# A change to a kernel

A Trainium2 kernel in raw Bass. Each change is traced through the code before it is run; then its result is given, and at the end why.

## The kernel

This version passes the check below. Parts that the changes do not touch are left out, as marked.

~~~python
from contextlib import ExitStack
import concourse.bass as bass
from concourse import mybir
F32 = mybir.dt.float32
F16 = mybir.dt.float16
BF16 = mybir.dt.bfloat16
U8 = mybir.dt.uint8
ALU = mybir.AluOpType
ACT = mybir.ActivationFunctionType
AX = mybir.AxisListType
# ... lines 11 to 16 stand in the diff
EPS = 1e-5
CLIP = 1e-5
QMAX = 127.0
MASKED = 1e30
LOWEST = -1e28
def gated_xattn_ffn(nc, x, ctx, mask, g_x, g_f, w1, b1, ln_g, ln_b, w2, b2, out):
    B, S, D = x.shape
    F = w1.shape[0]
    assert S == P and ctx.shape[1] == P and B % GT == 0 and D == 2 * P and F % P == 0
    NG = B // GT
    DC = D // P
    FC = F // P
    HALF = F // 2
    SCALE = float(D) ** -0.5
# ... lines 31 to 33 left out
    with ExitStack() as stack:
        def sb(name, shape, dt=F32):
            return stack.enter_context(nc.sbuf_tensor(name, shape, dt))
        def bank(name, shape, dt=F32):
            return stack.enter_context(nc.psum_tensor(name, shape, dt))
        def sem(name):
            return stack.enter_context(nc.semaphore(name))
        ident = sb("ident", [P, P])
        ident16 = sb("ident16", [P, P], F16)
        identb = sb("identb", [P, P], BF16)
        ones = sb("ones", [P, P])
        ones_row = sb("ones_row", [1, P], BF16)
# ... lines 46 to 49 left out
        nscale_g = sb("nscale_g", [P, GT])
        over_f = sb("over_f", [P, GT])
        mask_u8 = sb("mask_u8", [1, B * P], U8)
        mask_row = sb("mask_row", [1, B * P], BF16)
        gates = sb("gates", [P, 2])
        tg = sb("tg", [P, 2])
        w1_in = sb("w1_in", [P, FC, D])
        w2_in = sb("w2_in", [P, DC, F])
        w1_q = sb("w1_q", [P, FC, D], BF16)
        w2_q = sb("w2_q", [P, DC, F], BF16)
        w1T = sb("w1T", [P, DC, F], BF16)
        w2T = sb("w2T", [P, FC, D], BF16)
        absum8 = sb("absum8", [P, 2, FC])
        absum = sb("absum", [P, 2])
        wmean = sb("wmean", [P, 2])
        winv = sb("winv", [P, 2])
        unit1 = sb("unit1", [P, 1])
        unit2 = sb("unit2", [P, 1])
# ... lines 68 to 73 stand in the diff
        b2_in = sb("b2_in", [P, D])
        b2g = sb("b2g", [P, D])
        x_in = sb("x_in", [P, GT, D])
        ctx_in = sb("ctx_in", [P, GT, D])
# ... lines 78 to 83 stand in the diff
        nrs = sb("nrs", [P, GT])
        xcT = sb("xcT", [P, GT, 4, P])
# ... lines 86 to 93 left out
        x1 = sb("x1", [P, GT, D])
        m_st = sb("m_st", [P, GT, 6])
        m_mv = sb("m_mv", [P, GT, 2])
        x1_c = sb("x1_c", [P, GT, D])
# ... lines 98 to 109 left out
        a1 = sb("a1", [P, GT])
        inv_a1 = sb("inv_a1", [P, GT])
        q1 = sb("q1", [P, GT, D], F16)
        qT = sb("qT", [P, GT, DC, P], BF16)
# ... lines 114 to 116 left out
        rT = sb("rT", [KB, GT, P], BF16)
        h_s = sb("h_s", [P, GT, F])
        h_g = sb("h_g", [P, GT, F])
        h_y = sb("h_y", [P, GT, F])
        sum_h = sb("sum_h", [P, GT])
        nmu = sb("nmu", [P, GT])
        sum_v = sb("sum_v", [P, GT])
# ... lines 124 to 126 left out
        sum_y = sb("sum_y", [P, GT])
# ... lines 128 to 133 left out
        rc2 = sb("rc2", [P, GT])
        c2 = sb("c2", [P, GT])
# ... lines 136 to 155 stand in the diff
        s_const, s_ident = sem("s_const"), sem("s_ident")
        s_maskrow, s_b1 = sem("s_maskrow"), sem("s_b1")
        s_b1rows = sem("s_b1rows")
# ... lines 159 to 165 stand in the diff
            ("s_tp", "s_xcT", "s_sc", "s_smax", "s_nb", "s_exp"))
        s_pt, s_probsT, s_pv, s_den, s_x1 = (sem(s) for s in ("s_pt", "s_probsT", "s_pv", "s_den", "s_x1"))
        s_mst, s_mmv, s_x1c, s_amax1 = (sem(s) for s in ("s_mst", "s_mmv", "s_x1c", "s_amax1"))
        s_pool1, s_f1, s_k1, s_a1, s_inv = (sem(s) for s in ("s_pool1", "s_f1", "s_k1", "s_a1", "s_inv"))
        s_q1, s_q1t, s_qT, s_rp, s_rpart, s_rt, s_rT = (sem(s) for s in
            ("s_q1", "s_q1t", "s_qT", "s_rp", "s_rpart", "s_rt", "s_rT"))
        s_z, s_silu, s_res = sem("s_z"), sem("s_silu"), sem("s_res")
        s_gelu, s_nmu, s_sv, s_t, s_y, s_sy, s_amax2 = (sem(s) for s in
            ("s_gelu", "s_nmu", "s_sv", "s_t", "s_y", "s_sy", "s_amax2"))
        s_vh, s_rstdh, s_ms2, s_rrms2, s_k2, s_c2 = (sem(s) for s in
            ("s_vh", "s_rstdh", "s_ms2", "s_rrms2", "s_k2", "s_c2"))
        s_q2, s_q2t, s_q2T, s_o, s_out, st_out = (sem(s) for s in
            ("s_q2", "s_q2t", "s_q2T", "s_o", "s_out", "st_out"))
# ... lines 179 to 184 stand in the diff
                if not (isinstance(n, int) and n == 0):
                    sp.wait_ge(s_x1, n * GT)
                sp.dma_start(x_in[:, :, :], x_g[bass.ds(n, 1)].rearrange("o s t d -> (o s) t d")).then_inc(ld_x, 16)
                sp.dma_start(ctx_in[:, :, :], ctx_g[bass.ds(n, 1)].rearrange("o m t d -> (o m) t d")).then_inc(ld_ctx, 16)
            def store(n):
# ... lines 190 to 205 stand in the diff
            pool.memset(ident[:, :], 0.0).then_inc(s_const, 1)
            pool.memset(ident16[:, :], 0.0).then_inc(s_const, 1)
            pool.memset(identb[:, :], 0.0).then_inc(s_const, 1)
            pool.wait_ge(s_const, 3)
            for m in (ident, ident16, identb):
                pool.affine_select(out=m[:, :], in_=m[:, :], compare_op=ALU.not_equal, fill=1.0, base=0,
                                   pattern=[[-1, P]], channel_multiplier=1).then_inc(s_ident, 1)
# ... lines 213 to 225 stand in the diff
                pool.wait_ge(s_ve, n + 1)
                pool.tensor_tensor(rstd[:, :], ve[:, :], power_g[:, :], ALU.pow).then_inc(s_rstd, 1)
# ... lines 228 to 236 stand in the diff
                pool.wait_ge(s_pool1, n * steps + 2)
                pool.tensor_tensor(rr1[:, :], rstd1[:, :], rstd1[:, :], ALU.mult).then_inc(s_pool1, 1)
                pool.wait_ge(s_pool1, n * steps + 3)
                pool.tensor_tensor(ms1[:, :], rr1[:, :], m_mv[:, :, 1], ALU.mult).then_inc(s_pool1, 1)
                pool.wait_ge(s_pool1, n * steps + 4)
# ... lines 242 to 246 left out
            def inverse_parts(n):
                steps = 4
# ... lines 249 to 254 left out
                pool.tensor_tensor(r_part[:, :, 3:6], bcast(r_rest1[:, :], PARTS), bcast(zero_g[:, :], PARTS),
                                   ALU.add).then_inc(s_rp, 1)
                pool.wait_ge(s_rp, n * steps + 3)
                pool.tensor_tensor(r_rest2[:, :], r_rest1[:, :], r_part[:, :, 3], ALU.subtract).then_inc(s_rp, 1)
                pool.wait_ge(s_rp, n * steps + 4)
# ... lines 260 to 271 stand in the diff
                pool.wait_ge(s_vh, n * 2 + 1)
                pool.tensor_tensor(ve_h2[:, :], ve_h[:, :], eps_g[:, :], ALU.add).then_inc(s_vh, 1)
                pool.wait_ge(s_vh, n * 2 + 2)
                pool.tensor_tensor(rstd_h[:, :], ve_h2[:, :], power_g[:, :], ALU.pow).then_inc(s_rstdh, 1)
            def powers_y(n):
                pool.wait_ge(s_sy, (n + 1) * GT)
                pool.tensor_tensor(ms2[:, :], sum_y[:, :], over_f[:, :], ALU.mult).then_inc(s_ms2, 1)
                pool.wait_ge(s_ms2, n * 2 + 1)
# ... lines 280 to 298 stand in the diff
            act.dma_start(gates[:, 1:2], g_f.rearrange("(a n) -> a n", a=1).partition_broadcast(P)).then_inc(ld_gates, 16)
            act.dma_start(mask_u8[:, :], mask.rearrange("b m -> (b m)").rearrange("(a n) -> a n", a=1)).then_inc(ld_mask, 16)
            act.dma_start(b1_in[:, :], b1.rearrange("(k p) -> k p", p=P)).then_inc(ld_b1, 16)
            act.dma_start(b2_in[:, :], b2.rearrange("(a n) -> a n", a=1).partition_broadcast(P)).then_inc(ld_small, 16)
            act.dma_start(lng[:, :], ln_g.rearrange("(a n) -> a n", a=1).partition_broadcast(P)).then_inc(ld_small, 16)
# ... lines 304 to 405 stand in the diff
            def quantised(n):
                for t in range(GT):
                    pe.wait_ge(s_q1, n * GT + t + 1)
                    for c in range(DC):
                        last = pe.transpose(ps_q[:, t, c, :], q1[:, t, c * P:(c + 1) * P], ident16[:, :])
                last.then_inc(s_q1t, 1)
                pe.wait_ge(s_rpart, n + 1)
# ... lines 413 to 463 stand in the diff
                dve.wait_ge(ld_x, 16 * (n + 1))
                for t in range(GT):
                    last = dve.bn_stats(x_st[:, t, :], x_in[:, t, :])
                last.then_inc(s_xst, 1)
                dve.wait_ge(s_xst, n + 1).then_inc(gate_xs, 1)
# ... lines 469 to 478 stand in the diff
                dve.wait_ge(s_rs, n + 1)
                dve.wait_ge(s_smax, n + 1)
                dve.scalar_tensor_tensor(out=nbias[:, :], in0=smax[:, :], scalar=LOWEST, in1=nrs[:, :],
                                         op0=ALU.max, op1=ALU.mult).then_inc(s_nb, 1)
            def gate(n):
                dve.wait_ge(s_exp, (n + 1) * GT)
                dve.tensor_scalar(den1[:, :], den[:, :], 0.5, None, ALU.max).then_inc(s_den, 1)
                dve.wait_ge(s_den, n * 3 + 1)
                dve.reciprocal(rden[:, :], den1[:, :]).then_inc(s_den, 1)
                dve.wait_ge(s_den, n * 3 + 2)
                dve.tensor_scalar(rgate[:, :], rden[:, :], tg[:, 0:1], None, ALU.mult).then_inc(s_den, 1)
            def attended(n):
# ... lines 491 to 498 left out
                for t in range(GT):
                    last = dve.bn_stats(m_st[:, t, :], x1[:, t, :])
                last.then_inc(s_mst, 1)
                dve.wait_ge(s_mst, n + 1).then_inc(gate_ms, 1)
# ... lines 503 to 512 stand in the diff
                dve.wait_ge(s_f1, n + 1)
                dve.wait_ge(s_amax1, n + 1)
                dve.tensor_tensor(nm1[:, :], amax1[:, :], f1[:, :], ALU.mult).then_inc(s_k1, 1)
                dve.wait_ge(s_k1, n * 3 + 1)
# ... lines 517 to 522 stand in the diff
                                         op0=ALU.mult, op1=ALU.mult).then_inc(s_a1, 1)
                dve.wait_ge(s_a1, n * 2 + 1)
                dve.reciprocal(inv_a1[:, :], a1[:, :]).then_inc(s_inv, 1)
            def quantise1(n):
                dve.wait_ge(s_a1, n * 2 + 2)
                for t in range(GT):
                    dve.tensor_scalar(q1[:, t, :], x1_c[:, t, :], c1[:, t:t + 1], MAGIC, ALU.mult, ALU.add).then_inc(s_q1, 1)
            def copy1(n):
                dve.wait_ge(s_q1t, n + 1)
                dve.tensor_scalar(qT[:, :, :, :].rearrange("p t c s -> p (t c s)"),
                                  ps_q.rearrange("p t c s -> p (t c s)"), MAGIC, None, ALU.subtract)\
                   .then_inc(s_qT, 1)
                dve.wait_ge(s_rt, n + 1)
                dve.tensor_copy(rT[:, :, :], ps_r[0:KB, :, :]).then_inc(s_rT, 1)
            def mean(n):
                dve.wait_ge(s_gelu, (n + 1) * GT)
                dve.tensor_scalar(nmu[:, :], sum_h[:, :], -1.0 / F, None, ALU.mult).then_inc(s_nmu, 1)
            def norm(n, t):
                dve.wait_ge(s_nmu, n + 1)
                dve.scalar_tensor_tensor(out=h_y[:, t, :], in0=h_g[:, t, :], scalar=nmu[:, t:t + 1], in1=lng[:, :],
                                         op0=ALU.add, op1=ALU.mult).then_inc(s_t, 1)
            def norm2(n, t):
                dve.wait_ge(s_rstdh, n + 1)
                dve.wait_ge(s_t, n * GT + t + 1)
                dve.scalar_tensor_tensor(out=h_y[:, t, :], in0=h_y[:, t, :], scalar=rstd_h[:, t:t + 1], in1=lnb[:, :],
                                         op0=ALU.mult, op1=ALU.add).then_inc(s_y, 1)
            def row_max2(n, t):
                dve.wait_ge(s_y, n * GT + t + 1)
                dve.tensor_reduce(amax2[:, t:t + 1], h_y[:, t, :], AX.X, ALU.max, apply_absolute_value=True)\
                   .then_inc(s_amax2, 1)
# ... lines 553 to 564 left out
            def quantise2(n, t):
                dve.wait_ge(s_c2, n * 2 + 2)
                dve.tensor_scalar(q2[:, t, :], h_y[:, t, :], c2[:, t:t + 1], MAGIC, ALU.mult, ALU.add).then_inc(s_q2, 1)
            def copy2(n, t):
                dve.wait_ge(s_q2t, n * GT + t + 1)
# ... lines 570 to 681 stand in the diff
    import numpy as _np
# ... lines 683 to 696 left out
~~~

## The check

Each version is built for the chip and then run in the instruction-level simulator with its race detector on. The run must end, and the outputs must be finite and agree with the reference within bounds. A version can fail by a data race, a semaphore race, a deadlock, NaN or inf, wrong values, a read of memory that it has not written, or a refusal by the build. The simulator fills memory that was never written with NaN and refuses most reads of bytes that still belong to an earlier tile. The race detector takes semaphore waits and drains, with what follows from them, as order. Queue order serves between TensorE's matmuls and transposes, except in the row-tile case below; on another engine it does not order a compute instruction's write after an earlier compute instruction's read, whatever the distance. It also counts as data races, when nothing orders them, two engines on one PSUM bank and 32-partition quadrant, reads included; two matmuls from different row tiles of one tiling mode into one bank and quadrant; and two Pool instructions in which different Q7 cores both read or both write the same 16 partitions, the cores being counted from each operand's start partition. A wait on an engine's compute instruction covers its earlier compute instructions. Most reads of SBUF or PSUM bytes last written under another tensor's name are refused, padding included.

## Change 1, to the kernel above

~~~diff
--- before.py
+++ after.py
@@ -11,6 +11,7 @@
 P = 128
 GT = 4
 PARTS = 3
+ZB = 3
 KB = 16
 MAGIC = 1536.0
 ROUND32 = 1.5 * 2.0 ** 23
@@ -68,6 +69,7 @@
         b1_in = sb("b1_in", [FC, P])
         b1_rest = sb("b1_rest", [FC, 2, P])
         b1_part = sb("b1_part", [FC, PARTS, P], BF16)
+        round_c = sb("round_c", [P, 1])
         b1_rows = sb("b1_rows", [KB, F], BF16)
         lng = sb("lng", [P, F])
         lnb = sb("lnb", [P, F])
@@ -78,6 +80,9 @@
         x_st = sb("x_st", [P, GT, 6])
         x_mv = sb("x_mv", [P, GT, 2])
         x_c = sb("x_c", [P, GT, D])
+        minus_g = sb("minus_g", [P, GT])
+        x_nm = sb("x_nm", [P, GT])
+        m_nm = sb("m_nm", [P, GT])
         ve = sb("ve", [P, GT])
         rstd = sb("rstd", [P, GT])
         rs = sb("rs", [P, GT])
@@ -136,20 +141,19 @@
         a2 = sb("a2", [P, GT])
         q2 = sb("q2", [P, GT, F], F16)
         q2T = sb("q2T", [P, 2, FC, P], BF16)
-        res = sb("res", [P, GT, D])
-        ps_a = bank("ps_a", [P, 4, 512])
-        ps_tr = ps_a
-        ps_s = ps_a[:, 2, :].rearrange("p (t m) -> p t m", t=GT)
-        ps_pt = ps_a[:, 3, :].rearrange("p (t s) -> p t s", t=GT)
-        ps_v = ps_a[:, 0:2, :].rearrange("p b (t d) -> p (b t) d", t=2)
-        ps_z = ps_a[:, :, :].rearrange("p (z h) f -> p z (h f)", z=2)
-        ps_q = ps_a[:, 2, :].bitcast(F16).rearrange("p (t c s) -> p t c s", t=GT, c=DC)
-        ps_r = ps_a[:, 3, 0:GT * P // 2].bitcast(BF16).rearrange("p (t s) -> p t s", t=GT)
-        ps_q2 = bank("ps_q2", [P, 2, FC, P], F16)
-        ps_o = bank("ps_o", [P, 2, 512])
-        ps_w = ps_a[:, 0:2, :].rearrange("p b f -> p (b f)").bitcast(BF16)
-        ps_w2 = ps_a[:, 2:4, :].rearrange("p b f -> p (b f)").bitcast(BF16)
-        ps_m = ps_o[:, 0, 0:2]
+        res = sb("res", [P, B, D])
+        ps_z = bank("ps_z", [P, ZB, HALF])
+        ps_q2 = bank("ps_q2", [P, FC, P], F16)
+        ps_o = bank("ps_o", [P, 512])
+        ps_f = bank("ps_f", [P, 3, 512])
+        ps_s = ps_f[:, 2, :].rearrange("p (t m) -> p t m", t=GT)
+        ps_pt = ps_f[:, 0, :].rearrange("p (t s) -> p t s", t=GT)
+        ps_v = ps_f[:, 1:3, :].rearrange("p b (t d) -> p (b t) d", t=2)
+        ps_q = ps_f[:, 0, :].bitcast(F16).rearrange("p (t c s) -> p t c s", t=GT, c=DC)
+        ps_r = ps_f[:, 1, 0:GT * P // 2].bitcast(BF16).rearrange("p (t s) -> p t s", t=GT)
+        ps_w = ps_z[:, 0:2, :].rearrange("p b f -> p (b f)").bitcast(BF16)
+        ps_w2 = (ps_z[:, 2, :].bitcast(BF16), ps_q2[:, :, :].rearrange("p k s -> p (k s)").bitcast(BF16))
+        ps_m = ps_o[:, 0:2]
         ld_small, ld_mask, ld_b1, ld_gates, ld_rows = (sem(s) for s in
             ("ld_small", "ld_mask", "ld_b1", "ld_gates", "ld_rows"))
         ld_w1, ld_w2, ld_x, ld_ctx = sem("ld_w1"), sem("ld_w2"), sem("ld_x"), sem("ld_ctx")
@@ -159,7 +163,9 @@
         s_wa, s_wsum, s_wmean, s_wr, s_wq = (sem(s) for s in ("s_wa", "s_wsum", "s_wmean", "s_wr", "s_wq"))
         s_wt, s_wT = sem("s_wt"), sem("s_wT")
         s_tanh, s_b2g = sem("s_tanh"), sem("s_b2g")
-        gate_xs, gate_ms = sem("gate_xs"), sem("gate_ms")
+        gate_xs, gate_ms, gate_xc, gate_x1c = sem("gate_xs"), sem("gate_ms"), sem("gate_xc"), sem("gate_x1c")
+        s_nmx, s_nm1 = sem("s_nmx"), sem("s_nm1")
+        s_wabs2, s_wround, s_wunit, s_b1part = sem("s_wabs2"), sem("s_wround"), sem("s_wunit"), sem("s_b1part")
         s_xst, s_xmv, s_xc, s_ve, s_rstd, s_rs = (sem(s) for s in
             ("s_xst", "s_xmv", "s_xc", "s_ve", "s_rstd", "s_rs"))
         s_tp, s_xcT, s_sc, s_smax, s_nb, s_exp = (sem(s) for s in
@@ -179,6 +185,15 @@
         block = stack.enter_context(nc.Block())
         def bcast(ap, n):
             return ap.unsqueeze(2).broadcast_to([P, GT, n])
+        def schedule(eng, step):
+            step(0, True, False, False)
+            step(1, True, True, False)
+            with eng.Fori(2, NG) as n:
+                step(n, True, True, True)
+            step(NG, False, True, True)
+            step(NG + 1, False, False, True)
+        def dyn(tile, at, size=1):
+            return tile[:, at:at + size] if isinstance(at, int) else tile[:, bass.ds(at, size)]
         @block.sync
         def _(sp):
             def load(n):
@@ -190,16 +205,17 @@
                 for h in range(2):
                     sp.wait_ge(s_out, n * GT + 2 * h + 2)
                     sp.dma_start(out_g[bass.ds(n, 1), h].rearrange("o s t d -> (o s) t d"),
-                                 res[:, 2 * h:2 * h + 2, :]).then_inc(st_out, 16)
+                                 dyn(res, n * GT + 2 * h, 2)).then_inc(st_out, 16)
             load(0)
             sp.dma_start(w1_in[:, :, :], w1.rearrange("(k p) d -> p k d", p=P)).then_inc(ld_w1, 16)
             sp.dma_start(w2_in[:, :, :], w2.rearrange("(k p) i -> p k i", p=P)).then_inc(ld_w2, 16)
             load(1)
-            with sp.Fori(1, NG - 1) as n:
+            load(2)
+            with sp.Fori(2, NG - 1) as n:
+                store(n - 2)
                 load(n + 1)
-                store(n - 1)
-            store(NG - 2)
-            store(NG - 1)
+            for n in range(NG - 3, NG):
+                store(n)
             sp.wait_ge(st_out, 16 * 2 * NG)
         @block.gpsimd
         def _(pool):
@@ -213,13 +229,35 @@
             pool.memset(ones[:, :], 1.0).then_inc(s_const, 1)
             pool.memset(ones_row[:, :], 1.0).then_inc(s_const, 1)
             for tile, value in ((zero_g, 0.0), (eps_g, EPS), (power_g, -0.5), (scale_g, SCALE),
-                                (nscale_g, -SCALE), (over_f, 1.0 / F)):
+                                (nscale_g, -SCALE), (over_f, 1.0 / F), (minus_g, -1.0)):
                 pool.memset(tile[:, :], value).then_inc(s_const, 1)
             pool.memset(r_part[:, :, :], 0.0).then_inc(s_const, 1)
-            pool.wait_ge(s_const, 12)
-            pool.wait_ge(s_tanh, 1)
-            pool.wait_ge(ld_small, 16 * 3)
-            pool.tensor_scalar(b2g[:, :], b2_in[:, :], tg[:, 1:2], 0.0, ALU.mult, ALU.add).then_inc(s_b2g, 1)
+            pool.memset(b1_rows[:, :], 0.0).then_inc(s_const, 1)
+            pool.wait_ge(s_const, 14)
+            def masks():
+                pool.wait_ge(ld_mask, 16)
+                pool.tensor_scalar(mask_row[:, :], mask_u8[:, :], -1.0, MASKED, ALU.add, ALU.mult).then_inc(s_maskrow, 1)
+            def bias_parts():
+                pool.wait_ge(ld_b1, 16)
+                pool.tensor_copy(b1_part[:, 0, :], b1_in[:, :]).then_inc(s_b1, 1)
+                pool.wait_ge(s_b1, 1)
+                pool.tensor_tensor(b1_rest[:, 0, :], b1_in[:, :], b1_part[:, 0, :], ALU.subtract).then_inc(s_b1, 1)
+                pool.wait_ge(s_b1, 2)
+                pool.tensor_copy(b1_part[:, 1, :], b1_rest[:, 0, :]).then_inc(s_b1, 1)
+                pool.wait_ge(s_b1, 3)
+                pool.tensor_tensor(b1_rest[:, 1, :], b1_rest[:, 0, :], b1_part[:, 1, :], ALU.subtract).then_inc(s_b1, 1)
+                pool.wait_ge(s_b1, 4)
+                pool.tensor_copy(b1_part[:, 2, :], b1_rest[:, 1, :]).then_inc(s_b1part, 1)
+                pool.wait_ge(s_tanh, 1)
+                pool.wait_ge(ld_small, 16 * 3)
+                pool.tensor_scalar(b2g[:, :], b2_in[:, :], tg[:, 1:2], 0.0, ALU.mult, ALU.add).then_inc(s_b2g, 1)
+            def centre_x(n):
+                pool.wait_ge(s_xmv, n + 1)
+                pool.tensor_tensor(x_nm[:, :], x_mv[:, :, 0], minus_g[:, :], ALU.mult).then_inc(s_nmx, 1)
+                pool.wait_ge(s_nmx, n + 1).then_inc(gate_xc, 1)
+                for t in range(GT):
+                    pool.tensor_scalar(x_c[:, t, :], x_in[:, t, :], x_nm[:, t:t + 1], 1.0, ALU.add, ALU.mult)\
+                        .then_inc(s_xc, 1)
             def powers_x(n):
                 pool.wait_ge(s_xmv, n + 1)
                 pool.tensor_tensor(ve[:, :], x_mv[:, :, 1], eps_g[:, :], ALU.add).then_inc(s_ve, 1)
@@ -228,9 +266,16 @@
                 pool.wait_ge(s_rstd, n + 1)
                 pool.tensor_tensor(rs[:, :], rstd[:, :], scale_g[:, :], ALU.mult)
                 pool.tensor_tensor(nrs[:, :], rstd[:, :], nscale_g[:, :], ALU.mult).then_inc(s_rs, 1)
+            def centre_x1(n):
+                pool.wait_ge(s_mmv, n + 1)
+                pool.tensor_tensor(m_nm[:, :], m_mv[:, :, 0], minus_g[:, :], ALU.mult).then_inc(s_nm1, 1)
+                pool.wait_ge(s_nm1, n + 1).then_inc(gate_x1c, 1)
+                for t in range(GT):
+                    pool.tensor_scalar(x1_c[:, t, :], x1[:, t, :], m_nm[:, t:t + 1], 1.0, ALU.add, ALU.mult)\
+                        .then_inc(s_x1c, 1)
             def powers_x1(n):
+                steps = 6
                 pool.wait_ge(s_mmv, n + 1)
-                steps = 6
                 pool.tensor_tensor(ve1[:, :], m_mv[:, :, 1], eps_g[:, :], ALU.add).then_inc(s_pool1, 1)
                 pool.wait_ge(s_pool1, n * steps + 1)
                 pool.tensor_tensor(rstd1[:, :], ve1[:, :], power_g[:, :], ALU.pow).then_inc(s_pool1, 1)
@@ -260,12 +305,9 @@
                 pool.tensor_tensor(r_part[:, :, 6:9], bcast(r_rest2[:, :], PARTS), bcast(zero_g[:, :], PARTS),
                                    ALU.add).then_inc(s_rpart, 1)
             def residual(n):
-                if not (isinstance(n, int) and n == 0):
-                    pool.wait_ge(st_out, 16 * 2 * n)
-                else:
-                    pool.wait_ge(s_b2g, 1)
-                for t in range(GT):
-                    pool.tensor_tensor(res[:, t, :], x1[:, t, :], b2g[:, :], ALU.add).then_inc(s_res, 1)
+                for t in range(GT):
+                    pool.tensor_tensor(dyn(res, n * GT + t), x1[:, t:t + 1, :], b2g[:, :].unsqueeze(1), ALU.add)\
+                        .then_inc(s_res, 1)
             def powers_h(n):
                 pool.wait_ge(s_sv, (n + 1) * GT)
                 pool.tensor_tensor(ve_h[:, :], sum_v[:, :], over_f[:, :], ALU.mult).then_inc(s_vh, 1)
@@ -280,19 +322,25 @@
                 pool.tensor_tensor(ms2e[:, :], ms2[:, :], eps_g[:, :], ALU.add).then_inc(s_ms2, 1)
                 pool.wait_ge(s_ms2, n * 2 + 2)
                 pool.tensor_tensor(rrms2[:, :], ms2e[:, :], power_g[:, :], ALU.pow).then_inc(s_rrms2, 1)
-            powers_x(0)
-            powers_x1(0)
-            inverse_parts(0)
-            residual(0)
-            with pool.Fori(1, NG) as n:
-                powers_x(n)
-                powers_h(n - 1)
-                powers_x1(n)
-                powers_y(n - 1)
-                inverse_parts(n)
-                residual(n)
-            powers_h(NG - 1)
-            powers_y(NG - 1)
+            def step(n, front, mid, tail):
+                if front:
+                    centre_x(n)
+                if tail:
+                    powers_y(n - 2)
+                if front:
+                    powers_x(n)
+                if isinstance(n, int) and n == 0:
+                    masks()
+                    bias_parts()
+                if front:
+                    centre_x1(n)
+                    powers_x1(n)
+                    inverse_parts(n)
+                if mid:
+                    powers_h(n - 1)
+                if front:
+                    residual(n)
+            schedule(pool, step)
         @block.scalar
         def _(act):
             act.dma_start(gates[:, 0:1], g_x.rearrange("(a n) -> a n", a=1).partition_broadcast(P)).then_inc(ld_gates, 16)
@@ -304,102 +352,128 @@
             act.dma_start(lnb[:, :], ln_b.rearrange("(a n) -> a n", a=1).partition_broadcast(P)).then_inc(ld_small, 16)
             act.wait_ge(ld_gates, 32)
             act.activation(tg[:, :], gates[:, :], ACT.Tanh).then_inc(s_tanh, 1)
-            act.wait_ge(s_b1, 4)
-            for i in range(PARTS):
-                for j in range(PARTS):
-                    act.dma_start(b1_rows[PARTS * i + j:PARTS * i + j + 1, :].rearrange("o (k p) -> o k p", p=P),
-                                  b1_part[:, j, :]).then_inc(ld_rows, 16)
+            def abs_w2():
+                act.wait_ge(ld_w2, 16)
+                for i in range(4):
+                    act.activation(h_s[:, i // 2, (i % 2) * HALF:(i % 2 + 1) * HALF],
+                                   w2_in[:, i // 2, (i % 2) * HALF:(i % 2 + 1) * HALF],
+                                   ACT.Abs, accum_out=absum8[:, 1, i:i + 1]).then_inc(s_wabs2, 1)
+            def round_weights():
+                act.wait_ge(s_wunit, 1)
+                for i, w_in in enumerate((w1_in, w2_in)):
+                    flat = w_in[:, :, :].rearrange("p a b -> p (a b)")
+                    act.activation(flat, flat, ACT.Identity, scale=winv[:, i:i + 1], bias=round_c[:, 0:1])\
+                       .then_inc(s_wround, 1)
+            def bias_rows():
+                act.wait_ge(s_b1part, 1)
+                for i in range(PARTS):
+                    for j in range(PARTS):
+                        act.dma_start(b1_rows[PARTS * i + j:PARTS * i + j + 1, :].rearrange("o (k p) -> o k p", p=P),
+                                      b1_part[:, j, :]).then_inc(ld_rows, 16)
             def copy_xc(n, t):
                 act.wait_ge(s_tp, n * GT + t + 1)
-                act.activation(xcT[:, t, :, :].rearrange("p a b -> p (a b)"), ps_tr[:, t % 2, :], ACT.Copy)\
+                act.activation(xcT[:, t, :, :].rearrange("p a b -> p (a b)"), ps_f[:, t % 2, :], ACT.Copy)\
                    .then_inc(s_xcT, 1)
             def softmax(n):
                 act.wait_ge(s_nb, n + 1)
                 for t in range(GT):
                     act.activation(probs[:, t, :], ps_s[:, t, :], ACT.Exp, bias=nbias[:, t:t + 1],
                                    scale=rs[:, t:t + 1], accum_out=den[:, t:t + 1]).then_inc(s_exp, 1)
+            def copy_probs(n):
                 act.wait_ge(s_pt, n + 1)
                 act.activation(probsT[:, :, :], ps_pt, ACT.Copy).then_inc(s_probsT, 1)
-            def silu(n):
-                if not (isinstance(n, int) and n == 0):
-                    act.wait_ge(s_sv, n * GT)
-                for t in range(GT):
-                    act.wait_ge(s_z, n * GT + t + 1)
-                    act.activation(h_s[:, t, :], ps_z[:, t % 2, :], ACT.Silu, scale=a1[:, t:t + 1]).then_inc(s_silu, 1)
+            def silu(n, t):
+                for h in range(2):
+                    i = 2 * t + h
+                    act.wait_ge(s_z, n * GT * 2 + i + 1)
+                    act.activation(h_s[:, t, h * HALF:(h + 1) * HALF], ps_z[:, i % ZB, :], ACT.Silu,
+                                   scale=a1[:, t:t + 1]).then_inc(s_silu, 1)
             def gelu(n, t):
-                act.wait_ge(s_silu, n * GT + t + 1)
+                act.wait_ge(s_silu, (n * GT + t + 1) * 2)
                 act.activation(h_g[:, t, :], h_s[:, t, :], ACT.Gelu, accum_out=sum_h[:, t:t + 1]).then_inc(s_gelu, 1)
-            def variance(n):
+            def variance(n, t):
                 act.wait_ge(s_nmu, n + 1)
-                for t in range(GT):
-                    act.activation(h_s[:, t, :], h_g[:, t, :], ACT.Square, bias=nmu[:, t:t + 1],
-                                   accum_out=sum_v[:, t:t + 1]).then_inc(s_sv, 1)
-            def square(n):
-                for t in range(GT):
-                    act.wait_ge(s_y, n * GT + t + 1)
-                    act.activation(h_g[:, t, :], h_y[:, t, :], ACT.Square, accum_out=sum_y[:, t:t + 1]).then_inc(s_sy, 1)
-            for t in range(GT):
-                copy_xc(0, t)
-            softmax(0)
-            silu(0)
-            with act.Fori(1, NG) as n:
-                for t in range(GT):
-                    gelu(n - 1, t)
-                    copy_xc(n, t)
-                variance(n - 1)
-                softmax(n)
-                square(n - 1)
-                silu(n)
-            for t in range(GT):
-                gelu(NG - 1, t)
-            variance(NG - 1)
-            square(NG - 1)
+                act.activation(h_s[:, t, :], h_g[:, t, :], ACT.Square, bias=nmu[:, t:t + 1],
+                               accum_out=sum_v[:, t:t + 1]).then_inc(s_sv, 1)
+            def square(n, t):
+                act.wait_ge(s_y, n * GT + t + 1)
+                act.activation(h_g[:, t, :], h_y[:, t, :], ACT.Square, accum_out=sum_y[:, t:t + 1]).then_inc(s_sy, 1)
+            def step(n, front, mid, tail):
+                if mid:
+                    silu(n - 1, 0)
+                    silu(n - 1, 1)
+                if front:
+                    copy_xc(n, 0)
+                if mid:
+                    silu(n - 1, 2)
+                if front:
+                    copy_xc(n, 1)
+                if mid:
+                    silu(n - 1, 3)
+                if front:
+                    copy_xc(n, 2)
+                    copy_xc(n, 3)
+                if isinstance(n, int) and n == 0:
+                    abs_w2()
+                if front:
+                    softmax(n)
+                    copy_probs(n)
+                if isinstance(n, int) and n == 0:
+                    bias_rows()
+                    round_weights()
+                if mid:
+                    for t in range(GT):
+                        gelu(n - 1, t)
+                    for t in range(GT):
+                        variance(n - 1, t)
+                    for t in range(GT):
+                        square(n - 1, t)
+            schedule(act, step)
         @block.tensor
         def _(pe):
-            pe.wait_ge(s_const, 12)
-            pe.wait_ge(s_ident, 3)
-            pe.wait_ge(s_wsum, 2)
-            pe.matmul(ps_m, ones[:, :], absum[:, :], start=True, stop=True).then_inc(s_wmean, 1)
-            pe.wait_ge(s_wq, 1)
-            for k in range(FC):
+            def weights():
+                pe.wait_ge(s_wsum, 1)
+                pe.matmul(ps_m, ones[:, :], absum[:, :], start=True, stop=True).then_inc(s_wmean, 1)
+                pe.wait_ge(s_wq, 1)
+                for k in range(FC):
+                    for c in range(DC):
+                        last = pe.transpose(ps_w[:, c * F + k * P:c * F + (k + 1) * P], w1_q[:, k, c * P:(c + 1) * P],
+                                            identb[:, :])
+                last.then_inc(s_wt, 1)
+                pe.wait_ge(s_wq, 2)
+                for k in range(FC):
+                    for c in range(DC):
+                        at = (k * DC + c) * P
+                        last = pe.transpose(ps_w2[at // F][:, at % F:at % F + P], w2_q[:, c, k * P:(k + 1) * P],
+                                            identb[:, :])
+                last.then_inc(s_wt, 1)
+            def turn(n, t):
+                if t == 0:
+                    pe.wait_ge(ld_ctx, 16 * (n + 1))
+                    if not (isinstance(n, int) and n == 0):
+                        pe.wait_ge(s_qT, n)
+                        pe.wait_ge(s_rT, n)
+                pe.wait_ge(s_xc, n * GT + t + 1)
+                if t >= 2:
+                    pe.wait_ge(s_xcT, n * GT + t - 1)
                 for c in range(DC):
-                    last = pe.transpose(ps_w[:, c * F + k * P:c * F + (k + 1) * P], w1_q[:, k, c * P:(c + 1) * P], identb[:, :])
-            last.then_inc(s_wt, 1)
-            pe.wait_ge(s_wq, 2)
-            for k in range(FC):
+                    pe.transpose(ps_f[:, t % 2, c * P:(c + 1) * P], x_c[:, t, c * P:(c + 1) * P], ident[:, :])
                 for c in range(DC):
-                    last = pe.transpose(ps_w2[:, k * D + c * P:k * D + (c + 1) * P], w2_q[:, c, k * P:(k + 1) * P], identb[:, :])
-            last.then_inc(s_wt, 1)
-            pe.wait_ge(s_maskrow, 1)
+                    last = pe.transpose(ps_f[:, t % 2, (2 + c) * P:(3 + c) * P], ctx_in[:, t, c * P:(c + 1) * P],
+                                        ident[:, :])
+                last.then_inc(s_tp, 1)
             def scores(n, t):
                 pe.wait_ge(s_xcT, n * GT + t + 1)
                 pe.matmul(ps_s[:, t, :], xcT[:, t, 0, :], xcT[:, t, 2, :], start=True, stop=False)
                 pe.matmul(ps_s[:, t, :], xcT[:, t, 1, :], xcT[:, t, 3, :], start=False, stop=False)
-                at = (n * GT + t) * P
-                row = mask_row[:, at:at + P] if isinstance(n, int) else mask_row[:, bass.ds(at, P)]
-                pe.matmul(ps_s[:, t, :], ones_row[:, :], row, start=False, stop=True).then_inc(s_sc, 1)
-            def attend(n):
-                if isinstance(n, int) and n == 0:
-                    pe.wait_ge(s_wT, 2)
-                else:
-                    pe.wait_ge(s_silu, n * GT)
-                pe.wait_ge(ld_ctx, 16 * (n + 1))
-                for t in range(GT):
-                    pe.wait_ge(s_xc, n * GT + t + 1)
-                    if t >= 2:
-                        pe.wait_ge(s_xcT, n * GT + t - 1)
-                    for c in range(DC):
-                        pe.transpose(ps_tr[:, t % 2, c * P:(c + 1) * P], x_c[:, t, c * P:(c + 1) * P], ident[:, :])
-                    for c in range(DC):
-                        last = pe.transpose(ps_tr[:, t % 2, (2 + c) * P:(3 + c) * P], ctx_in[:, t, c * P:(c + 1) * P], ident[:, :])
-                    last.then_inc(s_tp, 1)
-                    if t:
-                        scores(n, t - 1)
-                scores(n, GT - 1)
+                pe.matmul(ps_s[:, t, :], ones_row[:, :], dyn(mask_row, (n * GT + t) * P, P), start=False, stop=True)\
+                  .then_inc(s_sc, 1)
+            def turn_probs(n):
                 for t in range(GT):
                     pe.wait_ge(s_exp, n * GT + t + 1)
                     last = pe.transpose(ps_pt[:, t, :], probs[:, t, :], ident[:, :])
                 last.then_inc(s_pt, 1)
+            def read_out(n):
                 pe.wait_ge(s_probsT, n + 1)
                 for t in range(GT):
                     pe.matmul(ps_v[:, t, :], probsT[:, t, :], ctx_in[:, t, :], start=True, stop=True).then_inc(s_pv, 1)
@@ -413,51 +487,63 @@
                 for t in range(GT):
                     last = pe.transpose(ps_r[0:KB, t, :], r_part[:, t, :], identb[:, :])
                 last.then_inc(s_rt, 1)
-                pe.wait_ge(s_qT, n + 1)
-                pe.wait_ge(s_rT, n + 1)
             def hidden(n, t):
-                if t >= 2:
-                    pe.wait_ge(s_silu, n * GT + t - 1)
-                for c in range(DC):
-                    for h in range(2):
-                        pe.matmul(ps_z[:, t % 2, h * HALF:(h + 1) * HALF], qT[:, t, c, :],
-                                  w1T[:, c, h * HALF:(h + 1) * HALF], start=(c == 0), stop=False)
+                if t == 0:
+                    pe.wait_ge(s_qT, n + 1)
+                    pe.wait_ge(s_rT, n + 1)
                 for h in range(2):
-                    last = pe.matmul(ps_z[:, t % 2, h * HALF:(h + 1) * HALF], rT[:, t, :],
-                                     b1_rows[:, h * HALF:(h + 1) * HALF], start=False, stop=True)
-                last.then_inc(s_z, 1)
+                    i = 2 * t + h
+                    if i >= ZB:
+                        pe.wait_ge(s_silu, n * GT * 2 + i - ZB + 1)
+                    elif not (isinstance(n, int) and n == 0):
+                        pe.wait_ge(s_silu, n * GT * 2)
+                    z = ps_z[:, i % ZB, :]
+                    for c in range(DC):
+                        pe.matmul(z, qT[:, t, c, :], w1T[:, c, h * HALF:(h + 1) * HALF], start=(c == 0), stop=False)
+                    pe.matmul(z, rT[:, t, :], b1_rows[:, h * HALF:(h + 1) * HALF], start=False, stop=True)\
+                      .then_inc(s_z, 1)
+            def turn_q2(n, t):
+                pe.wait_ge(s_q2, n * GT + t + 1)
+                if t:
+                    pe.wait_ge(s_q2T, n * GT + t)
+                for k in range(FC):
+                    last = pe.transpose(ps_q2[:, k, :], q2[:, t, k * P:(k + 1) * P], ident16[:, :])
+                last.then_inc(s_q2t, 1)
             def result(n, t):
-                pe.wait_ge(s_q2, n * GT + t + 1)
-                if t >= 2:
-                    pe.wait_ge(s_q2T, n * GT + t - 1)
+                pe.wait_ge(s_q2T, n * GT + t + 1)
+                if t:
+                    pe.wait_ge(s_out, n * GT + t)
                 for k in range(FC):
-                    last = pe.transpose(ps_q2[:, t % 2, k, :], q2[:, t, k * P:(k + 1) * P], ident16[:, :])
-                last.then_inc(s_q2t, 1)
-                pe.wait_ge(s_q2T, n * GT + t + 1)
-                if t >= 2:
-                    pe.wait_ge(s_out, n * GT + t - 1)
-                for k in range(FC):
-                    last = pe.matmul(ps_o[:, t % 2, 0:D], q2T[:, t % 2, k, :], w2T[:, k, :], start=(k == 0), stop=(k == FC - 1))
+                    last = pe.matmul(ps_o[:, 0:D], q2T[:, t % 2, k, :], w2T[:, k, :], start=(k == 0), stop=(k == FC - 1))
                 last.then_inc(s_o, 1)
-            attend(0)
-            quantised(0)
-            pe.wait_ge(ld_rows, 16 * PARTS * PARTS)
-            pe.wait_ge(s_b1rows, 1)
-            for t in range(GT):
-                hidden(0, t)
-            with pe.Fori(1, NG) as n:
-                attend(n)
-                result(n - 1, 0)
-                result(n - 1, 1)
-                quantised(n)
-                hidden(n, 0)
-                hidden(n, 1)
-                result(n - 1, 2)
-                result(n - 1, 3)
-                hidden(n, 2)
-                hidden(n, 3)
-            for t in range(GT):
-                result(NG - 1, t)
+            def step(n, front, mid, tail):
+                first = isinstance(n, int) and n == 0
+                for t in range(GT):
+                    if mid:
+                        hidden(n - 1, t)
+                    if front:
+                        turn(n, t)
+                        if first and t == 0:
+                            pe.wait_ge(s_maskrow, 1)
+                        if t:
+                            scores(n, t - 1)
+                    if tail:
+                        turn_q2(n - 2, t)
+                        result(n - 2, t)
+                if front:
+                    scores(n, GT - 1)
+                if first:
+                    weights()
+                if front:
+                    turn_probs(n)
+                    read_out(n)
+                    quantised(n)
+                if first:
+                    pe.wait_ge(ld_rows, 16 * PARTS * PARTS)
+                    pe.wait_ge(s_wT, 3)
+            pe.wait_ge(s_const, 14)
+            pe.wait_ge(s_ident, 3)
+            schedule(pe, step)
         @block.vector
         def _(dve):
             def x_stats(n):
@@ -469,10 +555,6 @@
                 for t in range(GT):
                     last = dve.bn_aggr(x_mv[:, t, :], x_st[:, t, :])
                 last.then_inc(s_xmv, 1)
-            def x_centre(n):
-                dve.wait_ge(s_xmv, n + 1)
-                for t in range(GT):
-                    dve.tensor_scalar(x_c[:, t, :], x_in[:, t, :], x_mv[:, t, 0:1], None, ALU.subtract).then_inc(s_xc, 1)
             def row_max(n):
                 dve.wait_ge(s_sc, (n + 1) * GT)
                 dve.tensor_reduce(smax[:, :], ps_s, AX.X, ALU.max).then_inc(s_smax, 1)
@@ -503,10 +585,7 @@
                 for t in range(GT):
                     last = dve.bn_aggr(m_mv[:, t, :], m_st[:, t, :])
                 last.then_inc(s_mmv, 1)
-            def x1_centre(n):
-                dve.wait_ge(s_mmv, n + 1)
-                for t in range(GT):
-                    dve.tensor_scalar(x1_c[:, t, :], x1[:, t, :], m_mv[:, t, 0:1], None, ALU.subtract).then_inc(s_x1c, 1)
+            def row_max1(n):
                 dve.wait_ge(s_x1c, (n + 1) * GT)
                 dve.tensor_reduce(amax1[:, :], x1_c[:, :, :], AX.X, ALU.max, apply_absolute_value=True).then_inc(s_amax1, 1)
             def scales1(n):
@@ -517,6 +596,10 @@
                 dve.tensor_scalar(cl1[:, :], nm1[:, :], CLIP, None, ALU.max).then_inc(s_k1, 1)
                 dve.wait_ge(s_k1, n * 3 + 2)
                 dve.reciprocal(rc1[:, :], cl1[:, :]).then_inc(s_k1, 1)
+                if not (isinstance(n, int) and n == 0):
+                    dve.wait_ge(s_silu, n * GT * 2)
+                else:
+                    dve.wait_ge(s_wunit, 1)
                 dve.tensor_scalar(a1[:, :], cl1[:, :], unit1[:, 0:1], None, ALU.mult).then_inc(s_a1, 1)
                 dve.wait_ge(s_k1, n * 3 + 3)
                 dve.scalar_tensor_tensor(out=c1[:, :], in0=rc1[:, :], scalar=QMAX, in1=f1[:, :],
@@ -570,112 +653,103 @@
                 if t >= 2:
                     dve.wait_ge(s_o, n * GT + t - 1)
                 dve.tensor_scalar(q2T[:, t % 2, :, :].rearrange("p k s -> p (k s)"),
-                                  ps_q2[:, t % 2, :, :].rearrange("p k s -> p (k s)"), MAGIC, None, ALU.subtract)\
+                                  ps_q2[:, :, :].rearrange("p k s -> p (k s)"), MAGIC, None, ALU.subtract)\
                    .then_inc(s_q2T, 1)
             def finish(n, t):
                 dve.wait_ge(s_o, n * GT + t + 1)
                 dve.wait_ge(s_res, n * GT + t + 1)
-                dve.scalar_tensor_tensor(out=res[:, t, :], in0=ps_o[:, t % 2, 0:D], scalar=a2[:, t:t + 1],
-                                         in1=res[:, t, :], op0=ALU.mult, op1=ALU.add).then_inc(s_out, 1)
-            dve.memset(b1_rows[:, :], 0.0).then_inc(s_b1, 1)
-            dve.wait_ge(ld_w1, 16)
-            dve.tensor_reduce(absum8[:, 0, :], w1_in[:, :, :], AX.X, ALU.add, apply_absolute_value=True).then_inc(s_wa, 1)
-            dve.wait_ge(ld_w2, 16)
-            dve.tensor_reduce(absum8[:, 1, :], w2_in[:, :, :].rearrange("p c (k d) -> p (c k) d", d=F * DC // FC), AX.X,
-                              ALU.add, apply_absolute_value=True).then_inc(s_wa, 1)
-            dve.wait_ge(s_wa, 2)
-            dve.tensor_reduce(absum[:, :], absum8[:, :, :], AX.X, ALU.add).then_inc(s_wsum, 2)
-            dve.wait_ge(s_wmean, 1)
-            dve.tensor_scalar(wmean[:, :], ps_m, 1.0 / (F * D), CLIP, ALU.mult, ALU.max).then_inc(s_wa, 1)
-            dve.wait_ge(s_wa, 3)
-            dve.reciprocal(winv[:, :], wmean[:, :]).then_inc(s_wa, 1)
-            dve.tensor_scalar(unit1[:, :], wmean[:, 0:1], 1.0 / QMAX, None, ALU.mult).then_inc(s_wa, 1)
-            dve.wait_ge(s_tanh, 1)
-            dve.tensor_scalar(unit2[:, :], wmean[:, 1:2], 1.0 / QMAX, tg[:, 1:2], ALU.mult, ALU.mult).then_inc(s_wa, 1)
-            dve.wait_ge(s_wa, 6)
-            for i, (w_in, w_q) in enumerate(((w1_in, w1_q), (w2_in, w2_q))):
-                flat = w_in[:, :, :].rearrange("p a b -> p (a b)")
-                dve.tensor_scalar(flat, flat, winv[:, i:i + 1], ROUND32, ALU.mult, ALU.add).then_inc(s_wr, 1)
-                dve.wait_ge(s_wr, i + 1)
-                dve.tensor_scalar(w_q[:, :, :].rearrange("p a b -> p (a b)"), flat, ROUND32, 1.0, ALU.subtract, ALU.min)\
-                   .then_inc(s_wq, 1)
-            dve.wait_ge(s_wt, 1)
-            dve.tensor_scalar(w1T[:, :, :].rearrange("p a b -> p (a b)"), ps_w, -1.0, None, ALU.max).then_inc(s_wT, 1)
-            dve.wait_ge(s_wt, 2)
-            dve.tensor_scalar(w2T[:, :, :].rearrange("p a b -> p (a b)"), ps_w2, -1.0, None, ALU.max).then_inc(s_wT, 1)
-            dve.wait_ge(ld_mask, 16)
-            dve.tensor_scalar(mask_row[:, :], mask_u8[:, :], 1.0, MASKED, ALU.subtract, ALU.mult).then_inc(s_maskrow, 1)
-            dve.wait_ge(ld_b1, 16)
-            dve.tensor_copy(b1_part[:, 0, :], b1_in[:, :]).then_inc(s_b1rows, 1)
-            dve.wait_ge(s_b1rows, 1)
-            dve.tensor_tensor(b1_rest[:, 0, :], b1_in[:, :], b1_part[:, 0, :], ALU.subtract).then_inc(s_b1, 1)
-            dve.wait_ge(s_b1, 2)
-            dve.tensor_copy(b1_part[:, 1, :], b1_rest[:, 0, :]).then_inc(s_b1rows, 1)
-            dve.wait_ge(s_b1rows, 2)
-            dve.tensor_tensor(b1_rest[:, 1, :], b1_rest[:, 0, :], b1_part[:, 1, :], ALU.subtract).then_inc(s_b1, 1)
-            dve.wait_ge(s_b1, 3)
-            dve.tensor_copy(b1_part[:, 2, :], b1_rest[:, 1, :]).then_inc(s_b1, 1)
-            x_stats(0)
-            x_centre(0)
-            row_max(0)
-            gate(0)
-            attended(0)
-            x1_centre(0)
-            scales1(0)
-            quantise1(0)
-            copy1(0)
-            dve.wait_ge(ld_small, 16 * 3)
-            with dve.Fori(1, NG) as n:
-                m = n - 1
-                x_stats(n)
-                x_centre(n)
-                mean(m)
-                norm(m, 0)
-                row_max(n)
-                norm(m, 1)
-                norm(m, 2)
-                norm(m, 3)
-                norm2(m, 0)
-                gate(n)
-                norm2(m, 1)
-                attended(n)
-                row_max2(m, 0)
-                row_max2(m, 1)
-                norm2(m, 2)
-                norm2(m, 3)
-                x1_centre(n)
-                row_max2(m, 2)
-                row_max2(m, 3)
-                scales1(n)
-                scales2(m)
-                quantise1(n)
-                quantise2(m, 0)
-                copy2(m, 0)
-                quantise2(m, 1)
-                finish(m, 0)
-                copy2(m, 1)
-                copy1(n)
-                quantise2(m, 2)
-                finish(m, 1)
-                copy2(m, 2)
-                quantise2(m, 3)
-                finish(m, 2)
-                copy2(m, 3)
-                finish(m, 3)
-            m = NG - 1
-            mean(m)
-            for t in range(GT):
-                norm(m, t)
-            for t in range(GT):
-                norm2(m, t)
-                row_max2(m, t)
-            scales2(m)
-            for t in range(GT):
-                quantise2(m, t)
-                copy2(m, t)
-                if t:
-                    finish(m, t - 1)
-            finish(m, GT - 1)
+                at = dyn(res, n * GT + t)
+                dve.scalar_tensor_tensor(out=at, in0=ps_o[:, 0:D].unsqueeze(1), scalar=a2[:, t:t + 1],
+                                         in1=at, op0=ALU.mult, op1=ALU.add).then_inc(s_out, 1)
+            def abs_w1():
+                dve.wait_ge(ld_w1, 16)
+                dve.tensor_reduce(absum8[:, 0, :], w1_in[:, :, :], AX.X, ALU.add, apply_absolute_value=True).then_inc(s_wa, 1)
+            def weight_scales():
+                dve.wait_ge(s_wabs2, 4)
+                dve.wait_ge(s_wa, 1)
+                dve.tensor_reduce(absum[:, 0:1], absum8[:, 0, :], AX.X, ALU.add)
+                dve.tensor_reduce(absum[:, 1:2], absum8[:, 1, 0:4], AX.X, ALU.add).then_inc(s_wsum, 1)
+                dve.wait_ge(s_wmean, 1)
+                dve.tensor_scalar(wmean[:, :], ps_m, 1.0 / (F * D), CLIP, ALU.mult, ALU.max).then_inc(s_wa, 1)
+                dve.wait_ge(s_wa, 2)
+                dve.tensor_scalar(unit1[:, :], wmean[:, 0:1], 1.0 / QMAX, None, ALU.mult)
+                dve.wait_ge(s_tanh, 1)
+                dve.tensor_scalar(unit2[:, :], wmean[:, 1:2], 1.0 / QMAX, tg[:, 1:2], ALU.mult, ALU.mult)
+                dve.reciprocal(winv[:, :], wmean[:, :]).then_inc(s_wunit, 1)
+            def clip_weights(i):
+                dve.wait_ge(s_wround, i + 1)
+                w_in, w_q = ((w1_in, w1_q), (w2_in, w2_q))[i]
+                dve.tensor_scalar(w_q[:, :, :].rearrange("p a b -> p (a b)"), w_in[:, :, :].rearrange("p a b -> p (a b)"),
+                                  ROUND32, 1.0, ALU.subtract, ALU.min).then_inc(s_wq, 1)
+            def copy_weights():
+                dve.wait_ge(s_wt, 1)
+                dve.tensor_scalar(w1T[:, :, :].rearrange("p a b -> p (a b)"), ps_w, -1.0, None, ALU.max).then_inc(s_wT, 1)
+                dve.wait_ge(s_wt, 2)
+                w2T_flat = w2T[:, :, :].rearrange("p a b -> p (a b)")
+                for i in range(2):
+                    dve.tensor_scalar(w2T_flat[:, i * F:(i + 1) * F], ps_w2[i], -1.0, None, ALU.max).then_inc(s_wT, 1)
+            def step(n, front, mid, tail):
+                m, k = n - 1, n - 2
+                first = isinstance(n, int) and n == 0
+                if front:
+                    x_stats(n)
+                if first:
+                    dve.memset(round_c[:, :], ROUND32)
+                    abs_w1()
+                if tail:
+                    scales2(k)
+                    quantise2(k, 0)
+                    quantise2(k, 1)
+                    copy2(k, 0)
+                    quantise2(k, 2)
+                    copy2(k, 1)
+                    finish(k, 0)
+                    quantise2(k, 3)
+                    copy2(k, 2)
+                    finish(k, 1)
+                    copy2(k, 3)
+                    finish(k, 2)
+                if front:
+                    row_max(n)
+                if tail:
+                    finish(k, 3)
+                if first:
+                    weight_scales()
+                if front:
+                    gate(n)
+                    attended(n)
+                if first:
+                    clip_weights(0)
+                    clip_weights(1)
+                if mid:
+                    if isinstance(n, int) and n == 1:
+                        dve.wait_ge(ld_small, 16 * 3)
+                    mean(m)
+                    norm(m, 0)
+                    norm(m, 1)
+                if front:
+                    row_max1(n)
+                if mid:
+                    norm(m, 2)
+                if front:
+                    scales1(n)
+                    quantise1(n)
+                if first:
+                    copy_weights()
+                if mid:
+                    norm(m, 3)
+                    norm2(m, 0)
+                if front:
+                    copy1(n)
+                if mid:
+                    row_max2(m, 0)
+                    norm2(m, 1)
+                    row_max2(m, 1)
+                    norm2(m, 2)
+                    row_max2(m, 2)
+                    norm2(m, 3)
+                    row_max2(m, 3)
+            schedule(dve, step)
 _INS = ['x', 'ctx_2048', 'mask_BxS2_bk0', 'g_xattn', 'g_ffn', 'L0_ffn_w1', 'L0_ffn_b1', 'L0_ffn_ln_g', 'L0_ffn_ln_b',
         'L0_ffn_w2', 'L0_ffn_b2']
 def kernel(**inputs):
~~~

### Trace

1. The diff in order.
 - Constants: `ZB = 3`.
 - Tiles: `round_c`, `minus_g`, `x_nm` and `m_nm` are added. `res` grows from `[P, GT, D]` to `[P, B, D]`.
 - PSUM: `ps_a` goes. `ps_z` takes 3 banks, `ps_q2` 1, `ps_o` 1, `ps_f` 3, with views for scores, probs, q, r and weights.
 - Semaphores: `gate_xc`, `gate_x1c`, `s_nmx`, `s_nm1`, `s_wabs2`, `s_wround`, `s_wunit` and `s_b1part`.
 - `schedule` and `dyn` are new: a three-stage pipeline, steps 0 to NG+1.
 - Sync: `load(2)` ahead of the loop, stores two groups behind.
 - Pool: `b1_rows` memset, masks, bias parts, centring, and `residual` without its store wait.
 - ACT: `abs_w2`, `round_weights`, `bias_rows`, half-width `silu`, a new step order.
 - PE: `weights()` moves into step 0; `turn`, `turn_probs`, `read_out`, `hidden`, `turn_q2` and `result` are reordered.
 - DVE: the weight preparation is split into functions placed inside step 0.

2. PSUM size. HALF fp32 values fill one bank if F = 1024, so FC = 8. `ps_q2` is 8·128·2 = 2048 bytes, one bank. The sum is 3+1+1+3 = 8 banks. `ps_w` holds 2·512·2 = 2048 bf16 values, which equals DC·F. `ps_w2` takes `at // F` of 0 for k = 0..3 and 1 for k = 4..7, so its two parts of 1024 match. This fits.

3. SBUF size. `res` grows with B, and B is not printed, so the total cannot be formed. Nothing printed shows an overflow.

4. Does `s_const` reach 14? The count is 3 identities, `ones`, `ones_row`, seven tiles with `minus_g`, `r_part` and `b1_rows`: 3+2+7+1+1 = 14. Pool and PE both wait for 14, so these values agree.

5. Who writes `round_c`, and is it ordered before ACT reads it? DVE memsets it early in step 0. ACT's `round_weights` begins with `act.wait_ge(s_wunit, 1)`, incremented by a later DVE instruction, and a wait covers earlier ones of that engine. It closes. `winv` is the very output that carries the increment, and `unit1` and `unit2` precede it.

6. Is the in-place write to `w1_in` and `w2_in` ordered after their reads? `abs_w1` increments `s_wa`, `abs_w2` increments `s_wabs2` four times, and `weight_scales` waits for both before `s_wunit`. The write follows both reads.

7. Loads and stores. `load(1)` waits for `s_x1` ≥ 4 and `load(2)` for ≥ 8, while w1 and w2 are queued before either. Trip n = 2 runs `store(0)` then `load(3)`; the last trip, n = NG-2, runs `store(NG-4)` then `load(NG-1)`; the remaining three stores follow. The sum is 2·NG stores, as the final wait expects. `res` now has a slot for each batch row, so dropping the `st_out` wait in `residual` leaves no reuse.

8. Step 0 across engines: `step(0, True, False, False)`, so `first` is true.
 PE runs `turn` and `scores` for t = 0..3, then:
 `if first: weights()`
 `if front: turn_probs(n); read_out(n); quantised(n)` in the printed order.
 Inside `weights()`: `pe.wait_ge(s_wsum, 1)`, the mean matmul with `s_wmean`, then `pe.wait_ge(s_wq, 1)`, transposes, `pe.wait_ge(s_wq, 2)`, transposes.
 So `turn_probs(0)`, the only source of the first `s_pt` increment, stands behind `s_wq` ≥ 2.

9. Who raises `s_wq`? Only `clip_weights(i)` on DVE, which first does `dve.wait_ge(s_wround, i + 1)`. The only increments of `s_wround` are in ACT's `round_weights`.
 ACT's order in step 0 is `copy_xc` 0..3, `abs_w2()`, `softmax(0)`, `copy_probs(0)`, then `bias_rows()` and `round_weights()`.
 `copy_probs(0)` begins `act.wait_ge(s_pt, n + 1)`, that is `s_pt` ≥ 1.

10. Could any engine slip past its place? Each engine has its own instruction stream, as the Trainium skill's architecture overview says, and engines meet only through semaphores. A wait in a stream holds what follows it there. TensorE's reordering, in its matmul page, is only a pull-ahead of weight loads; MATMULs stay in program order, and these transposes are matmuls.
 Values at the stop: `s_xcT` = 4, `s_sc` = 4, `s_wabs2` = 4, `s_exp` = 4, `s_wsum` = 1, `s_wmean` = 1, `s_wunit` = 1, `s_wround` = 0, `s_wq` = 0, `s_pt` = 0.
 PE waits for `s_wq` ≥ 1; that needs DVE after `s_wround` ≥ 1; that needs ACT past `s_pt` ≥ 1; that needs PE past `weights()`. The ring is closed by printed lines.

11. A second ring on the DVE side. `clip_weights(0)` stands after `gate(0)` and `attended(0)`. The opening of `attended` is left out, but `s_pv` is raised only in `read_out(0)`, behind the same `weights()`. The first ring does not depend on this.

12. Is anything met earlier on the way? `bias_parts` and `masks` on Pool rest on `ld_b1`, `ld_mask`, `s_tanh` and `ld_small`, all issued by ACT before its steps. `mask_row` is ready before `scores` by `pe.wait_ge(s_maskrow, 1)`. `abs_w2` writes `h_s` as scratch, and no other engine reads it then. `turn(0, 2)` reuses bank 0 of `ps_f` after `s_xcT` ≥ 1, and scores use bank 2. No conflict appears before the stop.

13. Weighing. The ring PE → DVE → ACT → PE in step 0 holds on every schedule and uses no data-dependent value. An SBUF refusal remains possible because B is unknown, but nothing printed points to it. The forecast is a hang in step 0, before any output is stored.

Verdict before the run: it deadlocks (chance of passing: 3 in 100).

### Result

The version deadlocked.

~~~text
DeadlockException: Deadlock detected!
simulate(): machine quiescent with 50 timeline(s) still parked — deadlock:
  core 0 I-1339: parked on SemWait { wait: SyncWait { sync_type: semaphore, id: 147, ant_name: Some("s_pv"), wait_mode: sem_ge_imm, wait_value: Some(2), wait_reg: None }, receive_overhead_ns: 7 }
  core 0 I-146: parked on SemWait { wait: SyncWait { sync_type: semaphore, id: 151, ant_name: Some("s_mmv"), wait_mode: sem_ge_imm, wait_value: Some(1), wait_reg: None }, receive_overhead_ns: 35 }
  core 0 I-419: parked on SemWait { wait: SyncWait { sync_type: semaphore, id: 145, ant_name: Some("s_pt"), wait_mode: sem_ge_imm, wait_value: Some(1), wait_reg: None }, receive_overhead_ns: 8 }
[cut]
~~~

## Trying a fix

Steps 8 to 10 found this fault. I-419, parked on `s_pt` ≥ 1, fits `copy_probs(0)`; I-146, on `s_mmv` ≥ 1, fits `centre_x1(0)`; `s_pv` ≥ 2 likely belongs to `attended(0)`, whose opening is left out. The rest is cut. The weight transposes need a place between `read_out(0)` and `quantised(0)`.

~~~diff
--- before.py
+++ after.py
@@ -435,4 +435,5 @@
                 pe.wait_ge(s_wsum, 1)
                 pe.matmul(ps_m, ones[:, :], absum[:, :], start=True, stop=True).then_inc(s_wmean, 1)
+            def turn_weights():
                 pe.wait_ge(s_wq, 1)
                 for k in range(FC):
@@ -538,4 +539,6 @@
                     turn_probs(n)
                     read_out(n)
+                    if first:
+                        turn_weights()
                     quantised(n)
                 if first:
~~~

The mean stays ahead of `gate(0)`, and probabilities and values no longer wait for `s_wq`. `clip_weights` then follows `attended(0)` and `round_weights`; `copy_weights` still precedes `copy1(0)`, as the transposes precede `quantised(0)`. The transposes use banks first needed by `hidden(0, 0)`, `hidden(0, 1)` and `turn_q2(0, 0)`. Steps 1 and 2 trace without a ring. The simulator was reached, so the build accepted the sizes. A race or rounding fault hidden by the hang remains the risk. Chance of passing: 83 in 100.

The patched version passed the check.

The run confirms that the split ends the hang and that no second fault hid behind it; the patched version was not run on a chip. It cures the ring and gives up only the transposes' place ahead of `turn_probs(0)`. "need a place between `read_out(0)` and `quantised(0)`" is too strict: by the printed waits, right after `quantised(0)` and before `pe.wait_ge(s_wT, 3)` serves too. The reading of `s_pv` guesses at left-out lines.

## Why change 1 failed

The deciding rule, from the Trainium skill's architecture overview and the code, is that each engine has its own stream and they meet only through semaphores. In the kernel before, DVE rounded, clipped and copied the weights ahead of `x_stats(0)`, and PE transposed them ahead of `attend(0)`, so no attention result was needed. A chip would hang too (not run): TensorE pulls ahead weight loads only.

The trace in hindsight. Steps 8 to 10 hold and decided it. Step 11 rested on the left-out opening of `attended`; the message's wait for `s_pv` ≥ 2 fits it. Its ring matters to the repair as well: moving only `turn_probs(0)` ahead of `weights()` would leave `clip_weights(0)` behind `attended(0)`. Step 3 left the SBUF total open because B is not printed; the run reached the simulator, so the build did not refuse it.

To carry over. When start-up work is moved inside the first step of a pipeline, take each wait in it, list what its producer's engine does first, and check that none of that needs work queued behind the wait.
